# A change to a kernel

A Trainium2 kernel in raw Bass. Each change is traced through the code before it is run; then its result is given, and at the end why.

## The inputs

From the reference program:

~~~python
kernel_name = 'mk_xattn_ffn_d4_seqx_r8_367e93'
~~~

The reference program's inputs, by name, type and shape:

~~~text
x: float32 [4, 512, 128]
ctx_1024: float32 [4, 77, 128]
mask_BxS2_bf1: bool [4, 77]
mask_Bx1xSxS2_fk1: float32 [4, 1, 512, 77]
mask_BxS2_bk0: bool [4, 77]
L0_xattn_Wq: float32 [128, 128]
L0_xattn_bq: float32 [128]
L0_xattn_Wk: float32 [128, 128]
L0_xattn_bk: float32 [128]
L0_xattn_Wv: float32 [128, 128]
L0_xattn_bv: float32 [128]
L0_xattn_Wo: float32 [128, 128]
L0_xattn_bo: float32 [128]
L0_ffn_Wg: float32 [128, 8]
L0_ffn_gamma: float32 [8, 128]
L0_ffn_beta: float32 [8, 128]
L0_ffn_W1: float32 [8, 128, 512]
L0_ffn_b1: float32 [8, 512]
L0_ffn_W2: float32 [8, 512, 128]
L0_ffn_b2: float32 [8, 128]
L1_xattn_ln_x_g: float32 [128]
L1_xattn_ln_x_b: float32 [128]
L1_xattn_ln_l_g: float32 [128]
L1_xattn_ln_l_b: float32 [128]
L1_xattn_qn_g: float32 [64]
L1_xattn_kn_g: float32 [64]
L1_xattn_Wq: float32 [128, 1024]
L1_xattn_Wkv: float32 [128, 2048]
L1_xattn_Wout: float32 [1024, 128]
L1_xattn_bout: float32 [128]
L1_ffn_router_w: float32 [8, 128]
L1_ffn_actor_w1: float32 [50, 128]
L1_ffn_actor_b1: float32 [50]
L1_ffn_actor_w2: float32 [6, 50]
L1_ffn_actor_b2: float32 [6]
L1_ffn_gate_w: float32 [8, 336, 128]
L1_ffn_up_w: float32 [8, 336, 128]
L1_ffn_down_w: float32 [8, 128, 336]
L2_xattn_wq: float32 [128, 128]
L2_xattn_bq: float32 [128]
L2_xattn_wk: float32 [128, 128]
L2_xattn_bk: float32 [128]
L2_xattn_wv: float32 [128, 128]
L2_xattn_bv: float32 [128]
L2_xattn_wo: float32 [128, 128]
L2_xattn_bo: float32 [128]
L2_ffn_P_w: float32 [64, 128]
L2_ffn_U1: float32 [12, 64]
L2_ffn_U2: float32 [12, 64]
L2_ffn_U3: float32 [12, 64]
L2_ffn_W1: float32 [12, 512, 128]
L2_ffn_W2: float32 [12, 128, 512]
L2_ffn_b2: float32 [12, 128]
L3_xattn_ln_gamma: float32 [128]
L3_xattn_ln_beta: float32 [128]
L3_xattn_Wq: float32 [128, 512]
L3_xattn_Wkv: float32 [128, 1024]
L3_xattn_Wout: float32 [512, 128]
L3_ffn_router_w: float32 [128, 8]
L3_ffn_router_b: float32 [8]
L3_ffn_sw1: float32 [128, 256]
L3_ffn_sb1: float32 [256]
L3_ffn_sw2: float32 [256, 128]
L3_ffn_sb2: float32 [128]
L3_ffn_rw1: float32 [8, 128, 256]
L3_ffn_rb1: float32 [8, 256]
L3_ffn_rw2: float32 [8, 256, 128]
L3_ffn_rb2: float32 [8, 128]
~~~

## The kernel

This version passes the check below. Parts that the changes do not touch are left out, as marked.

~~~python
import math
from collections import namedtuple
from contextlib import ExitStack
import concourse.bass as bass
from concourse import mybir
F32 = mybir.dt.float32
F32R = mybir.dt.float32r
U8 = mybir.dt.uint8
U32 = mybir.dt.uint32
ALU = mybir.AluOpType
ACT = mybir.ActivationFunctionType
AX = mybir.AxisListType
P = 128
BATCH, SEQ, KEYS = 4, 512, 77
TILES = BATCH * SEQ // P
TPB = SEQ // P
HALVES = 2
NORM_EPS = 1e-5
# ... lines 19 to 23 left out
ROWS = ["L0_bv", "L0_bo", "L1_bout", "L2_bv", "L2_bo", "L3f_rb", "L1f_b2"]
class Core:
    def __init__(self, nc, ctx, dram, layers):
        self.nc, self.ctx, self.dram, self.layers = nc, ctx, dram, layers
        self.ps = ctx.enter_context(nc.psum_tensor("banks", [P, 8, 512], F32))
        self.spread = {tag: nc.dram_tensor(f"spread_{tag}", (P, P), F32).ap() for tag in ("L0f", "L1f", "L3f")}
        self.resid = self.sb(ctx, "resid", [P, TILES, P])
        self.normT = self.sb(ctx, "normT", [P, TILES * P])
# ... lines 32 to 37 left out
        self.ident = self.sb(ctx, "ident", [P, P])
        self.vecs = self.sb(ctx, "vecs", [P, NVEC])
        self.rows = self.sb(ctx, "rows", [P, len(ROWS), P])
# ... lines 41 to 44 left out
        self.count12 = self.sb(ctx, "count12", [P, 12])
    def sb(self, ctx, name, shape, dt=F32):
        return ctx.enter_context(self.nc.sbuf_tensor(f"sb_{name}", shape, dt))
    def sem(self, name):
        return self.nc.alloc_semaphore(name)
# ... lines 50 to 55 left out
        at = VECS[name][0] + i
# ... lines 57 to 65 left out
    for _ in range(n):
        pe.matmul(c.ps[:, bank, 0:P], c.ident[:], c.ident[:], start=True, stop=True)
class InOrder:
    def __init__(self, eng, sem):
        self.eng, self.sem, self.n = eng, sem, 0
    def __call__(self, ins, base=0):
        self.n += 1
        ins.then_inc(self.sem, 1)
        self.eng.wait_ge(self.sem, base + self.n)
def bcast(ap, dims):
    for i, d in enumerate(dims):
        if d is not None:
# ... lines 78 to 84 stand in the diff
    early = c.ctx.enter_context(ExitStack())
    made = LatentContext(c, early)
    with nc.Block() as block:
        @block.sync
        def _(sp):
            sp.dma_start(c.resid[:], d["x"]).then_inc(x_in, 16)
            sp.dma_start(c.ctxT[:], d["ctxT"]).then_inc(loaded, 16)
            fetch.sync(sp)
            sp.dma_start(c.rows[:], d["rows"]).then_inc(loaded, 16)
            sp.wait_ge(loaded, 32)
        @block.gpsimd
        def _(pool):
# ... lines 97 to 103 left out
            pool.affine_select(out=c.ident[:], in_=c.ident[:], compare_op=ALU.not_equal, fill=1.0, base=0,
                               pattern=[[-1, P]], channel_multiplier=1)
            step(pool.affine_select(out=c.head16[:], in_=c.head16[:], compare_op=ALU.is_ge, fill=0.0, base=0,
                                    pattern=[[-8, 16]], channel_multiplier=1))
            step(pool.affine_select(out=c.head16[:], in_=c.head16[:], compare_op=ALU.is_ge, fill=0.0, base=7,
                                    pattern=[[8, 16]], channel_multiplier=-1))
            step(pool.memset(c.pairsum[0:64, 0:64], 1.0))
# ... lines 111 to 116 stand in the diff
            made.tensor(pe)
            norm.turn(pe, 0, 1)
            norm.turn(pe, 1, 2)
        @block.scalar
        def _(act):
            made.sync(act)
            act.dma_start(c.vecs[:], d["vecs"]).then_inc(vecs_in, 16)
            made.scalar(act, vecs_in)
            norm.roots(act, 0, 3)
            norm.take(act, 0, 1)
            norm.take(act, 1, 2)
# ... lines 128 to 137 left out
class Fetch:
    def __init__(self, c, tag, turn, tiles):
        self.tile, self.sem, self.loads, at = {}, {}, [], 0
        for name, shape, loads in tiles:
# ... lines 142 to 152 left out
    def sync(self, sp):
        for tile, loaded, source in self.loads:
            sp.dma_start(tile, source).then_inc(self.sem[loaded], 16)
# ... lines 156 to 163 stand in the diff
            "stats", "mean", "work", "square", "root", "inverse", "std2"))
        self.stage, self.normT, self.high, self.low = c.norm_stage, c.normT, c.norm_high, c.norm_low
        self.order, self.steps = c.sem(f"{tag}_norm_order"), 0
        self.var_ready, self.std_ready, self.staged, self.turned, self.ready, self.parted = (c.sem(f"{tag}_norm_{n}") for n in (
            "var_ready", "std_ready", "staged", "turned", "ready", "parted"))
        self.kinds = 1 if inner_eps is None else 2
    def step(self, dve, ins):
        self.steps += 1
        ins.then_inc(self.order, 1)
        dve.wait_ge(self.order, self.steps)
    def moments(self, dve, first, last):
        c, at = self.c, slice(first * TPB, last * TPB)
        for n in range(first * TPB, last * TPB):
            ins = dve.bn_stats(self.stats[:, n, :], c.resid[:, n, :])
        self.step(dve, ins)
        me, mo = self.stats[:, at, 1], self.stats[:, at, 4]
        half, gap, spread = (self.work[:, i, at] for i in range(3))
# ... lines 181 to 185 left out
        self.step(dve, dve.scalar_tensor_tensor(out=gap, in0=gap, scalar=0.25, in1=gap, op0=ALU.mult, op1=ALU.mult))
        self.step(dve, dve.tensor_tensor(spread, spread, gap, ALU.add))
        ins = dve.tensor_scalar(self.square[:, 0, at], spread, NORM_EPS, None, ALU.add)
        if self.inner_eps is not None:
            ins = dve.tensor_scalar(self.square[:, 1, at], spread, 1.0 + self.inner_eps, NORM_EPS * self.inner_eps, ALU.mult, ALU.add)
        ins.then_inc(self.var_ready, last - first)
    def roots(self, act, first, last):
        at = slice(first * TPB, last * TPB)
        act.wait_ge(self.var_ready, last)
        act.activation(self.root[:, 0:self.kinds, at], self.square[:, 0:self.kinds, at], ACT.Sqrt).then_inc(self.std_ready, last - first)
    def scales(self, dve, first, last):
        at = slice(first * TPB, last * TPB)
        dve.wait_ge(self.std_ready, last)
        self.step(dve, dve.reciprocal(self.inverse[:, 0:self.kinds, at], self.root[:, 0:self.kinds, at]))
# ... lines 200 to 216 stand in the diff
        out = self.normT[:, b * SEQ:(b + 1) * SEQ]
        if self.gain is None:
            ins = act.activation(out, self.c.ps[:, bank, :], ACT.Copy)
        else:
            ins = act.activation(out, self.c.ps[:, bank, :], ACT.Identity, bias=self.shift, scale=self.gain)
        ins.then_inc(self.ready, 1)
    def part(self, dve, b):
        self.wait(dve, b)
        at = slice(b * SEQ, (b + 1) * SEQ)
        self.step(dve, dve.tensor_copy(self.high[:, at], self.normT[:, at]))
        dve.tensor_tensor(self.low[:, at], self.normT[:, at], self.high[:, at], ALU.subtract).then_inc(self.parted, 1)
    def wait(self, eng, b=BATCH - 1):
        eng.wait_ge(self.ready, b + 1)
    def wait_parts(self, eng, b=BATCH - 1):
        eng.wait_ge(self.parted, b + 1)
# ... lines 232 to 238 stand in the diff
    GROUP = 4
    COLS = P // GROUP if FB == 1 else D
    GROUPS = H // GROUP
    PROBS = TPB
# ... lines 243 to 246 left out
    with ExitStack() as ctx:
# ... lines 248 to 265 left out
        prob, top = c.sb(ctx, f"{tag}_prob", [P, PROBS, H * KEYS]), c.sb(ctx, f"{tag}_top", [P, HALVES, H])
# ... lines 267 to 272 left out
        keep_in, order, prepared, bias_added = (c.sem(f"{tag}_{n}") for n in ("keep_in", "order", "prepared", "bias_added"))
        k_done, kT_ready, kdiag_ready, v_done, v_clear, v_ready = (c.sem(f"{tag}_{n}") for n in (
            "k_done", "kT_ready", "kdiag_ready", "v_done", "v_clear", "v_ready"))
        q_done, q_ready, scored, masked, shifted, exped = (c.sem(f"{tag}_{n}") for n in (
            "q_done", "q_ready", "scored", "masked", "shifted", "exped"))
# ... lines 278 to 282 left out
        if split:
            K_AT, V_AT, TURN = (0,), Y, 4
            BANKS = 4
# ... lines 286 to 294 left out
        with nc.Block() as block:
            @block.sync
            def _(sp):
# ... lines 298 to 303 stand in the diff
                    pool.memset(v_all[:], 0.0).then_inc(v_clear, 1)
                def low_keys(b):
                    member = c.head16[:].rearrange("p (a g) -> p g a", g=GROUP)
                    if b == 0:
                        pool.wait_ge(k_low_ready, 1)
                    pool.tensor_tensor(kdiag_low[:, b, 0].rearrange("p (g a) k -> p g a k", g=GROUP),
                                       bcast(kT_low[:, 0, b * KEYS:(b + 1) * KEYS], [GROUP, H // GROUP, None]),
                                       bcast(member, [None, None, KEYS]), ALU.mult).then_inc(kdiag_low_ready, 1)
                def low_queries(b):
                    pool.wait_ge(q_high_ready, b + 1)
                    pool.tensor_tensor(q_low[:, b % HALVES], qT[:, b % HALVES, 0, :], q_high[:, b % HALVES], ALU.subtract).then_inc(q_low_ready, 1)
                def add_bias(b):
                    at = slice(b * TPB, (b + HALVES) * TPB)
                    pool.tensor_tensor(c.resid[:, at], c.resid[:, at], bcast(c.row(f"{tag}_bo"), [HALVES * TPB, None]), ALU.add).then_inc(bias_added, 1)
# ... lines 318 to 322 left out
                def divide(n):
                    for x in range(2):
                        pool.wait_ge(summed, n * 2 + x + 1)
                        half = slice(x * HALF, (x + 1) * HALF)
                        grid = prob[:, n % PROBS, :].rearrange("p (h k) -> p h k", h=H)[:, half]
                        pool.tensor_tensor(grid, grid, bcast(rsum[:, n % PROBS, half], [None, KEYS]), ALU.mult).then_inc(normed, 1)
# ... lines 329 to 634 left out
    def __init__(self, c, ctx, tag, width, k, tiles=TILES):
        self.c, self.width, self.k, self.tiles = c, width, k, tiles
        self.top = c.sb(ctx, f"{tag}_top", [P, tiles, 8])
        self.place = c.sb(ctx, f"{tag}_place", [P, tiles, 8], U32)
        self.placef = c.sb(ctx, f"{tag}_placef", [P, tiles, 8])
        self.hit = c.sb(ctx, f"{tag}_hit", [P, tiles, width, k])
# ... lines 641 to 658 left out
    def mark(self, dve, step):
        step(dve.tensor_tensor(self.hit[:], bcast(self.c.count12[:, 0:self.width], [self.tiles, None, self.k]),
                               bcast(self.placef[:, :, 0:self.k], [None, self.width, None]), ALU.is_equal))
    def weigh(self, dve, step, weights):
        step(dve.tensor_tensor(self.hit[:], self.hit[:], bcast(weights, [None, self.width, None]), ALU.mult))
# ... lines 664 to 666 left out
    def __init__(self, c, ctx, tag, n, tiles=TILES):
        self.c, self.n = c, n
        self.lead = c.sb(ctx, f"{tag}_lead", [P, tiles])
        self.exps = c.sb(ctx, f"{tag}_exps", [P, tiles, n])
        self.shifted, self.exped = c.sem(f"{tag}_rows_shifted"), c.sem(f"{tag}_rows_exped")
    def vector(self, dve, step, rows, lead=None):
# ... lines 673 to 677 left out
    def shift(self, dve, rows, lead):
        dve.tensor_tensor(self.exps[:], rows, bcast(lead, [None, self.n]), ALU.subtract).then_inc(self.shifted, 1)
    def divide(self, dve, step):
        dve.wait_ge(self.exped, 1)
        step(dve.tensor_reduce(self.lead[:], self.exps[:], AX.X, ALU.add))
        step(dve.reciprocal(self.lead[:], self.lead[:]))
        step(dve.tensor_tensor(self.exps[:], self.exps[:], bcast(self.lead[:], [None, self.n]), ALU.mult))
    def scalar(self, act):
        act.wait_ge(self.shifted, 1)
        act.activation(self.exps[:], self.exps[:], ACT.Exp).then_inc(self.exped, 1)
class TopTwo:
    E, FIRST = 8, 0
    CHOOSE_AT, FINISH_AT = 0, 0
    def __init__(self, c, ctx, norm, fetch):
        self.c, self.norm, self.fetch = c, norm, fetch
        self.wg = fetch.tile["wg"]
        self.rows = c.sb(ctx, "L0f_rows", [P, TILES, self.E])
        self.weight = c.sb(ctx, "L0f_weight", [P, TILES, self.E])
        self.total = c.sb(ctx, "L0f_total", [P, TILES])
        self.own = c.sb(ctx, "L0f_own", [P, P])
        self.top = TopK(c, ctx, "L0f", self.E, 2)
        self.soft = Softmax(c, ctx, "L0f", 2)
        self.scored, self.order = c.sem("L0f_scored"), c.sem("L0f_route_order")
# ... lines 701 to 705 left out
    def scalar(self, act):
        self.soft.scalar(act)
    def rank(self, dve):
        c, norm = self.c, self.norm
        self.step = step = InOrder(dve, self.order)
# ... lines 711 to 715 left out
        step = self.step
        self.soft.vector(dve, step, self.top.top[:, :, 0:2], self.top.top[:, :, 0])
        self.top.spread(dve, step, self.soft.exps[:], self.weight[:])
    def finish(self, dve):
        norm, step = self.norm, self.step
        step(dve.tensor_reduce(self.total[:], self.weight[:], AX.X, ALU.add))
        step(dve.tensor_tensor(self.total[:], self.total[:], norm.inverse[:, 0, :], ALU.mult))
    def add_own(self, dve, n):
        c, norm = self.c, self.norm
# ... lines 725 to 727 left out
    E, FIRST = 8, 0
# ... lines 729 to 732 left out
        self.c, self.fetch = c, fetch
        self.wr, self.a1, self.a2 = (fetch.tile[n] for n in ("wr", "a1", "a2"))
        self.hid = c.sb(ctx, "L1f_hid", [self.HID, TILES * P])
        self.rows = c.sb(ctx, "L1f_rows", [P, TILES, self.E])
# ... lines 737 to 739 left out
        self.top = TopK(c, ctx, "L1f", self.E, self.E)
        self.pick = TopK(c, ctx, "L1f_pick", 8, 1)
        self.soft = Softmax(c, ctx, "L1f", self.E)
        self.scored, self.order = c.sem("L1f_scored"), c.sem("L1f_route_order")
        self.hid_done, self.hid_ready = c.sem("L1f_actor_done"), c.sem("L1f_actor_ready")
# ... lines 745 to 760 left out
    def scalar(self, act):
        self.soft.scalar(act)
        for b in range(BATCH):
            act.wait_ge(self.hid_done, b + 1)
            act.activation(self.hid[:, b * SEQ:(b + 1) * SEQ], self.c.ps[0:self.HID, self.BANKS[b], :], ACT.Gelu_apprx_tanh,
                           bias=self.c.vec("L1f_b1")[0:self.HID]).then_inc(self.hid_ready, 1)
    def rank(self, dve):
        c = self.c
        self.step = step = InOrder(dve, self.order)
# ... lines 770 to 775 left out
        c, step = self.c, self.step
# ... lines 777 to 782 left out
    def finish(self, dve):
        c, step = self.c, self.step
        step(dve.tensor_tensor(self.keep[:], bcast(c.count12[:, 0:self.E], [TILES, None]),
                               bcast(self.pick.placef[:, :, 0], [None, self.E]), ALU.is_le))
        step(dve.tensor_tensor(self.keep[:], self.keep[:], self.top.top[:], ALU.mult))
        self.top.spread(dve, step, self.keep[:], self.weight[:])
class TopProbs:
    E, FIRST = 9, 1
    CHOOSE_AT, FINISH_AT = 0, 0
    def __init__(self, c, ctx, norm, fetch):
        self.c, self.fetch = c, fetch
        self.wr = fetch.tile["wr"]
        self.rows = c.sb(ctx, "L3f_rows", [P, TILES, 8])
        self.weight = c.sb(ctx, "L3f_weight", [P, TILES, 8])
        self.top = TopK(c, ctx, "L3f", 8, 2)
        self.soft = Softmax(c, ctx, "L3f", 8)
        self.scored, self.order = c.sem("L3f_scored"), c.sem("L3f_route_order")
# ... lines 800 to 804 left out
    def scalar(self, act):
        self.soft.scalar(act)
    def rank(self, dve):
        c = self.c
        self.step = step = InOrder(dve, self.order)
# ... lines 810 to 817 left out
    def finish(self, dve):
        self.top.spread(dve, self.step, self.top.top[:, :, 0:2], self.weight[:])
def dense_experts(c, norm, fetch, nxt, tag, router_kind, kind, R, F, lag):
    nc, ps = c.nc, c.ps
# ... lines 822 to 824 left out
    W1, W2 = MM * F * R, F * P
    GAIN, SHIFT = W1 + F, W1 + F + 1
    func = {"relu": ACT.Relu, "gelu": ACT.Gelu, "swiglu": ACT.Silu}[kind]
    SLOTS, HBANKS, YBANKS, SIDE = lag + 1, 4 // MM, (4, 5, 6), 7
    FIRST_PART = 2 * SEQ
    with ExitStack() as ctx:
        route = router_kind(c, ctx, norm, fetch)
        E, FIRST, TURN_AT = route.E, route.FIRST, route.FINISH_AT + 1
        STEPS = E * BATCH
        w1, w2 = (fetch.tile[n] for n in ("w1", "w2"))
        b2 = None if gated else fetch.tile["b2"]
# ... lines 836 to 843 left out
        share, total = c.sb(ctx, f"{tag}_share", [P, HALVES, SEQ]), c.sb(ctx, f"{tag}_summed", [P, BATCH, SEQ])
        w_in, wide_in = [fetch.sem["first"], fetch.sem["second"]], c.pair(f"{tag}_wide_in")
        w1_parted, w2_parted, part_order, shift_done, shift_ready = (c.sem(f"{tag}_{n}") for n in (
            "w1_parted", "w2_parted", "part_order", "shift_done", "shift_ready"))
        hid_done, gate_ready, hid_read, high_ready, hid_ready, out_done, out_read, combined = (c.sem(f"{tag}_{n}") for n in (
            "hid_done", "gate_ready", "hid_read", "high_ready", "hid_ready", "out_done", "out_read", "combined"))
        routed, weight_turned, weight_ready, stored, wide_begun, back, added, weighed = (c.sem(f"{tag}_{n}") for n in (
            "routed", "weight_turned", "weight_ready", "stored", "wide_begun", "back", "added", "weighed"))
# ... lines 852 to 855 left out
        with nc.Block() as block:
# ... lines 857 to 1064 left out
            def _(dve):
# ... lines 1066 to 1124 left out
                def finish(b):
                    dve.wait_ge(back, b + 1)
                    x = c.resid[:, b * TPB:(b + 1) * TPB, :]
                    dve.tensor_tensor(x, ps[:, b, :].rearrange("p (t d) -> p t d", t=TPB), x, ALU.add).then_inc(added, 1)
# ... lines 1129 to 1141 left out
                for s in range(STEPS):
# ... lines 1143 to 1155 left out
                    if s == route.FINISH_AT:
                        route.finish(dve)
                        dve.engine_nop().then_inc(routed, 1)
# ... lines 1159 to 1162 left out
                    if s == STEPS - 2 and nxt is not None:
                        dve.wait_ge(added, 2)
                        nxt.norm.moments(dve, 0, 2)
                        nxt.norm.scales(dve, 0, 2)
# ... lines 1167 to 1172 stand in the diff
        self.c = c
        sb = lambda name, shape, dt=F32: c.sb(ctx, f"L1_{name}", shape, dt)
# ... lines 1175 to 1177 left out
        self.ones, self.all_one, self.top_wide = sb("ones", [P, P], F32R), sb("all_one", [P, 64]), sb("top_wide", [P, P])
        self.cx, self.stage = sb("cx", [KEYS, BATCH, P]), sb("cstage", [KEYS, BATCH, P])
        self.keep, self.keepT = sb("keep", [P, BATCH, KEYS], U8), sb("keepT", [KEYS, BATCH], U8)
        self.stats, self.work = sb("cstats", [KEYS, BATCH, 6]), sb("cwork", [KEYS, 6, BATCH])
        sem = lambda name: c.sem(f"L1_{name}")
        self.ctx_in, self.keep_in, self.order, self.prepared = sem("ctx_in"), sem("keep_in"), sem("corder"), sem("prepared")
        self.var_ready, self.std_ready, self.staged, self.turned, self.ready = (sem(n) for n in ("cvar_ready", "cstd_ready", "cstaged", "cturned", "ctx_ready"))
    def sync(self, sp):
        sp.dma_start(self.cx[:], self.c.dram["ctx"]).then_inc(self.ctx_in, 16)
        sp.dma_start(self.keep[:], self.c.dram["keep_L1"]).then_inc(self.keep_in, 16)
        sp.dma_start(self.keepT[:], self.c.dram["keep_L1T"]).then_inc(self.keep_in, 16)
    def gpsimd(self, pool):
        pool.memset(self.ones[:].bitcast(F32), 1.0)
        pool.memset(self.all_one[:], 1.0)
        pool.memset(self.top_wide[:], 0.0)
# ... lines 1193 to 1197 left out
    def scalar(self, act, vecs_in):
        act.wait_ge(self.var_ready, 1)
        act.activation(self.work[:, 4, :], self.work[:, 3, :], ACT.Sqrt).then_inc(self.std_ready, 1)
        act.wait_ge(vecs_in, 16)
        act.wait_ge(self.turned, 1)
        act.activation(self.cT[:], self.c.ps[:, 0, 0:BATCH * KEYS], ACT.Identity, bias=self.c.vec("L1_xb"), scale=self.c.vec("L1_xg")).then_inc(self.ready, 1)
    def vector(self, dve, vecs_in):
        step = InOrder(dve, self.order)
# ... lines 1206 to 1209 left out
        half, gap, spread, var, std, mean = (self.work[:, i, :] for i in range(6))
# ... lines 1211 to 1236 left out
def latent_attention(c, norm, fetch, nxt, made):
    nc, ps = c.nc, c.ps
    PAIRS, D, CTX = 8, 64, KEYS + 1
    CHUNKS = TPB + 1
# ... lines 1241 to 1245 left out
    for turn in range(TURNS + 1):
# ... lines 1247 to 1253 left out
    with ExitStack() as ctx:
# ... lines 1255 to 1268 left out
        probT, total = c.sb(ctx, "L1_probT", [P, CHUNKS, 2, SEQ]), c.sb(ctx, "L1_total", [P, 2, 2, SEQ])
        rsum, mixedT = fetch.tile["rsum"], c.sb(ctx, "L1_mixedT", [P, SEQ])
        w_in, out_in, w_parted, padded = (c.sem(f"L1_{n}") for n in ("w_in", "out_in", "w_parted", "padded"))
# ... lines 1272 to 1284 left out
        O, SIDE, ELSEWHERE = ps[:, 6, :], 7, {MT: None, KC: 4, NKC: 4, VC: 4, V4: 5, Y: 6, KL: 6}
# ... lines 1286 to 1308 left out
            def _(sp):
                weights = c.dram["L1_w"].rearrange("j p w f -> p j w f")
                sp.dma_start(w_more[:], weights[:, 1:, 0:2]).then_inc(w_in, 16)
                sp.dma_start(wo[:], c.dram["L1_wo"].rearrange("j p d -> p j d")).then_inc(out_in, 16)
                nxt.fetch.sync(sp)
# ... lines 1314 to 1363 left out
                def halves(out, ones_of, moving):
                    for h in range(2):
                        last = pe.matmul(out[HEAD[h]], ones_of(h), moving(h), start=True, stop=True)
                    return last
# ... lines 1368 to 1844 left out
def mixture_addressed(c, norm, fetch, nxt):
# ... lines 1846 to 1851 left out
    with ExitStack() as ctx:
# ... lines 1853 to 1878 left out
        SIDE = 6
# ... lines 1880 to 2132 left out
def program(nc, dram, out, layers=(0, 8)):
    with ExitStack() as ctx:
# ... lines 2135 to 2137 left out
        halves = lambda name, source: [(u, ("first", "second")[u], source(d[name][u])) for u in range(HALVES)]
        flat = lambda w: w.rearrange("r f d -> r (f d)")
        plain = lambda tag, blocks: [(f"w{n}", [P, blocks * P], [(None, "w", d[f"{tag}_w{n}"])]) for n in "kvq"] + [
# ... lines 2141 to 2148 stand in the diff
                     ("wr", [P, 8], [(None, "small", d["L1f_wr"])]), ("a1", [P, 50], [(None, "small", d["L1f_a1"])]), ("a2", [50, 6], [(None, "small", d["L1f_a2"])])]),
            ("L2", plain("L2", 1) + [("masks", [P, TILES, KEYS], [(None, "mask", d["L2_mask"])])]),
            ("L2f", [("pw", [P, 64], [(None, "small", d["L2f_pw"])]), ("u", [64, 36], [(None, "small", d["L2f_u"])]), ("b2", [12, P], [(None, "small", d["L2f_b2"])]),
                     ("w1", [P, HALVES, 4 * P], halves("L2f_w1", lambda w: w))]),
            ("L3", plain("L3", 4)),
# ... lines 2154 to 2162 stand in the diff
            Norm(c, "L2f", 5, split=True),
# ... lines 2164 to 2173 stand in the diff
            lambda *stage: mixture_addressed(c, *stage),
            lambda *stage: cross_attention(c, *stage, "L3", 8, 64, 64 ** -0.5, "barred"),
            lambda *stage: dense_experts(c, *stage, "L3f", TopProbs, "gelu", P, 2, 2),
# ... lines 2177 to 2186 left out
            def _(sp):
                sp.dma_start(out, c.resid[:]).then_inc(stored, 16)
                sp.wait_ge(stored, 16)
def laid_out(i):
# ... lines 2191 to 2202 left out
    rows = np.zeros((len(ROWS), P), np.float32)
    for n, k in enumerate(["L0_xattn_bv", "L0_xattn_bo", "L1_xattn_bout", "L2_xattn_bv", "L2_xattn_bo", "L3_ffn_router_b", "L1_ffn_actor_b2"]):
        rows[n, :a[k].size] = a[k]
    E = 8
    packed = lambda w, b, *more: np.concatenate([w, b.reshape(len(b), -1, P).transpose(0, 2, 1), *(m[:, :, None] for m in more)], 2)
    both = lambda n: np.concatenate([a[f"L3_ffn_s{n}"][None], a[f"L3_ffn_r{n}"]])
    ctx = a["ctx_1024"]
    got = {
# ... lines 2211 to 2215 left out
        **{f"L0_w{n}": a[f"L0_xattn_W{n}"].T for n in "qkv"}, "L0_wo": a["L0_xattn_Wo"].T[:, None],
        **{f"L2_w{n}": a[f"L2_xattn_w{n}"].T for n in "qkv"}, "L2_wo": a["L2_xattn_wo"].T[:, None],
# ... lines 2218 to 2225 stand in the diff
        "L1f_gu": np.stack([a["L1_ffn_gate_w"].transpose(0, 2, 1), a["L1_ffn_up_w"].transpose(0, 2, 1)], 2),
        "L1f_dn": a["L1_ffn_down_w"].transpose(0, 2, 1).reshape(E, 3, 112, P).transpose(0, 2, 1, 3),
# ... lines 2228 to 2236 left out
def kernel(**inputs):
# ... lines 2238 to 2241 left out
    dram = {k: nc.dram_tensor(k, v.shape, mybir.dt.from_np(v.dtype), kind="ExternalInput").ap() for k, v in arrays.items()}
# ... lines 2243 to 2246 left out
~~~

## The check

Each version is built for the chip and then run in the instruction-level simulator with its race detector on. The run must end, and the outputs must be finite and agree with the reference within bounds. A version can fail by a data race, a semaphore race, a deadlock, NaN or inf, wrong values, a read of memory that it has not written, or a refusal by the build. The simulator fills memory that was never written with NaN and refuses most reads of bytes that still belong to an earlier tile.

## Change 1, to the kernel above

~~~diff
--- before.py
+++ after.py
@@ -78,7 +78,7 @@
             ap = ap.unsqueeze(i + 1)
     shape = [ap.shape[0]] + [s if d is None else d for d, s in zip(dims, ap.shape[1:])]
     return ap.broadcast_to(shape)
-def constants(c, norm, fetch):
+def constants(c, norm, fetch, slots):
     nc, d = c.nc, c.dram
     loaded, x_in, built, vecs_in, ident_ready = c.sem("loaded"), c.sem("x_in"), c.sem("built"), c.sem("vecs_in"), c.sem("ident_ready")
     counts = c.ctx.enter_context(nc.sbuf_tensor("counts", [P, 12], mybir.dt.int32))
@@ -111,6 +111,7 @@
             step(pool.memset(c.pairsum[64:128, 64:128], 1.0))
             pool.engine_nop().then_inc(ident_ready, 1)
             made.gpsimd(pool)
+            slots.gpsimd(pool)
         @block.tensor
         def _(pe):
             pe.wait_ge(ident_ready, 1)
@@ -156,8 +157,8 @@
     def wait(self, eng, loaded):
         eng.wait_ge(self.sem[loaded], 16 * sum(load[1] == loaded for load in self.loads))
 class Norm:
-    def __init__(self, c, tag, turn, early=3, inner_eps=None, gain=None, shift=None, split=False):
-        self.early = early
+    def __init__(self, c, tag, turn, early=3, inner_eps=None, gain=None, shift=None, split=False, rows=None):
+        self.early, self.rows = early, rows
         self.c, self.split, self.inner_eps, self.gain, self.shift = c, split, inner_eps, gain, shift
         small = c.norm_small[turn % 2]
         self.stats, self.mean, self.work, self.square, self.root, self.inverse, self.std2 = (small[n] for n in (
@@ -200,17 +201,19 @@
         if self.inner_eps is not None:
             self.step(dve, dve.tensor_tensor(self.std2[:, at], self.root[:, 1, at], self.inverse[:, 0, at], ALU.mult))
     def normalise(self, dve, b):
-        if b >= HALVES:
+        if b >= HALVES and self.rows is None:
             dve.wait_ge(self.turned, b - HALVES + 1)
         for t in range(TPB):
             n = b * TPB + t
-            ins = dve.tensor_scalar(self.stage[:, b % HALVES, t, :], self.c.resid[:, n, :], self.mean[:, n:n + 1],
+            ins = dve.tensor_scalar(self.staged_tile(b, t), self.c.resid[:, n, :], self.mean[:, n:n + 1],
                                     self.inverse[:, self.kinds - 1, n:n + 1], ALU.subtract, ALU.mult)
         ins.then_inc(self.staged, 1)
+    def staged_tile(self, b, t):
+        return self.stage[:, b % HALVES, t, :] if self.rows is None else self.rows.staged(b)[:, t, :]
     def turn(self, pe, b, bank):
         pe.wait_ge(self.staged, b + 1)
         for t in range(TPB):
-            ins = pe.transpose(self.c.ps[:, bank, t * P:(t + 1) * P], self.stage[:, b % HALVES, t, :], self.c.ident[:])
+            ins = pe.transpose(self.c.ps[:, bank, t * P:(t + 1) * P], self.staged_tile(b, t), self.c.ident[:])
         ins.then_inc(self.turned, 1)
     def take(self, act, b, bank):
         act.wait_ge(self.turned, b + 1)
@@ -232,7 +235,7 @@
     def parts(self, a, e):
         return self.high[:, a:e], self.low[:, a:e]
 Following = namedtuple("Following", "norm fetch")
-def cross_attention(c, norm, fetch, nxt, tag, H, D, score_scale, mask):
+def cross_attention(c, norm, fetch, nxt, tag, H, D, score_scale, mask, slots=None):
     nc, ps = c.nc, c.ps
     FB = H * D // P
     HB = H // FB
@@ -298,6 +301,8 @@
                 if mask == "barred":
                     sp.dma_start(keep[:], c.dram[f"{tag}_mask"]).then_inc(keep_in, 16)
                 nxt.fetch.sync(sp)
+                if slots is not None:
+                    slots.sync(sp)
             @block.gpsimd
             def _(pool):
                 if biased:
@@ -1167,6 +1172,301 @@
                         nxt.norm.normalise(dve, 0)
                         nxt.norm.normalise(dve, 1)
                 finish(BATCH - 1)
+                dve.wait_ge(added, BATCH)
+SLOT = P
+BLOCKS = (2 * BATCH * SEQ + 8 * (SLOT - 1)) // SLOT
+WIDE = P + 2
+DEST = BATCH * SEQ + 1
+class Slots:
+    def __init__(self, c, ctx, fetch):
+        nc = c.nc
+        self.rows = fetch.tile["rows"]
+        self.zero = c.sb(ctx, "L0f_zero", [P, WIDE])
+        self.blocks = nc.dram_tensor("L0f_blocks", (BLOCKS * SLOT, WIDE), F32).ap()
+        self.results = nc.dram_tensor("L0f_results", (2 * DEST, P), F32).ap()
+        self.cleared = c.sem("L0f_cleared")
+    def staged(self, b):
+        return self.rows[:, b * TPB:(b + 1) * TPB, 0:P]
+    def gpsimd(self, pool):
+        pool.memset(self.zero[:], 0.0)
+    def sync(self, sp):
+        sp.dma_start(self.blocks.rearrange("(n p) w -> p n w", p=P), bcast(self.zero[:], [BLOCKS, None])).then_inc(self.cleared, 16)
+def sparse_experts(c, norm, fetch, nxt, slots):
+    nc, ps = c.nc, c.ps
+    E, F, BUFS, WBUFS, TALL = 8, 4, 4, 3, BATCH * SEQ // SLOT
+    W1, W2 = F * P + 6, F * P
+    BIAS, GAIN, SHIFT = F * P, F * P + F, F * P + F + 1
+    FACTS = F + 2
+    SCORES, RANKS, SHIFTS = 7, 6, 5
+    XBANKS, HBANKS, YBANKS, BACKS = (0, 1), (2, 3), (4, 5), (6, 7)
+    with ExitStack() as ctx:
+        I32 = mybir.dt.int32
+        sb = lambda name, shape, dt=F32: c.sb(ctx, f"L0f_{name}", shape, dt)
+        sem = lambda name: c.sem(f"L0f_{name}")
+        wg, b2 = (fetch.tile[n] for n in ("wg", "b2"))
+        w1, both = sb("w1", [P, E, W1]), sb("both", [P, WBUFS, W1 + W2])
+        rows, total, own = sb("scores", [P, TILES, E]), sb("total", [P, TILES]), sb("own", [P, P])
+        top, soft = TopK(c, ctx, "L0f", E, 2), Softmax(c, ctx, "L0f", 2)
+        before, ones = sb("before", [P, P]), sb("ones", [P, P])
+        counts = sb("counts", [P, 3, E + TILES, E])
+        counted = counts[:, 2, E:]
+        numbers, number = sb("numbers", [P, BLOCKS + TILES], I32), sb("number", [P, BLOCKS + TILES])
+        block_no, token_no = number[:, 0:BLOCKS], number[:, BLOCKS:]
+        lower, limit = sb("lower", [P, E, E]), sb("limit", [P, TALL])
+        filled, shifted = sb("filled", [P, E, TALL]), sb("shifted", [P, E, E])
+        blocks_of, begin, end = sb("blocks_of", [P, E]), sb("begin", [P, E]), sb("end", [P, E])
+        spot, chosen, slot = sb("spot", [P, TILES, E]), sb("chosen", [P, TILES, 2, E]), sb("slot", [P, TILES, 2])
+        slot_no = sb("slot_no", [P, TILES, 2], I32)
+        expert, expert_no, mine = sb("expert", [P, BLOCKS]), sb("expert_no", [P, BLOCKS], I32), sb("mine", [P, BLOCKS, E])
+        facts, facts_all, fact = sb("facts", [P, FACTS, E]), sb("facts_all", [P, BLOCKS, FACTS, E]), sb("fact", [P, BLOCKS, FACTS])
+        later_rows = sb("later_rows", [P, TILES, WIDE])
+        got = sb("got", [P, BUFS, WIDE])
+        share, dest = sb("share", [P, BLOCKS]), sb("dest", [P, BLOCKS], I32)
+        x, hid, y, out = sb("x", [P, 2, SLOT]), sb("hid", [P, 2, F, SLOT]), sb("y", [P, 2, SLOT]), sb("out", [P, BUFS, P])
+        returned = sb("returned", [P, 2, TILES, P])
+        built, numbered, w_in, copied = sem("built"), sem("numbered"), sem("w_in"), sem("copied")
+        scored, order, shift_done, counts_ready, ranked, placed, tabled, dealt = (sem(n) for n in (
+            "scored", "route_order", "shift_done", "counts_ready", "ranked", "placed", "tabled", "dealt"))
+        both_in = [sem(f"both_in{i}") for i in range(WBUFS)]
+        got_in = [sem(f"got_in{i}") for i in range(BUFS)]
+        sent = [sem(f"sent{i}") for i in range(BUFS)]
+        x_turned, x_ready, hid_done, hid_ready, noted, out_done, y_ready, back, out_ready = (sem(n) for n in (
+            "x_turned", "x_ready", "hid_done", "hid_ready", "noted", "out_done", "y_ready", "back", "out_ready"))
+        back_in, added = [sem(f"back_in{b}") for b in range(BATCH)], sem("added")
+        with nc.Block() as block:
+            @block.sync
+            def _(sp):
+                def load_both(j):
+                    if j >= WBUFS:
+                        sp.wait_ge(out_done, j - WBUFS + 1)
+                    e = sp.value_load(expert_no[0:1, j:j + 1], min_val=0, max_val=E - 1)
+                    sp.dma_start(both[:, j % WBUFS], c.dram["L0f_both"][bass.ds(e, 1)].rearrange("e p w -> p (e w)")).then_inc(both_in[j % WBUFS], 16)
+                sp.dma_start(w1[:], c.dram["L0f_both"][:, :, 0:W1].rearrange("e p w -> p e w")).then_inc(w_in, 16)
+                nxt.fetch.sync(sp)
+                sp.wait_ge(tabled, 1)
+                for j in range(WBUFS):
+                    load_both(j)
+                sp.wait_ge(dealt, 16 * 2 * TILES)
+                for j in range(BLOCKS):
+                    if j >= BUFS:
+                        sp.wait_ge(x_turned, j - BUFS + 1)
+                        sp.wait_ge(noted, j - BUFS + 1)
+                    sp.dma_start(got[:, j % BUFS], slots.blocks[j * SLOT:(j + 1) * SLOT]).then_inc(got_in[j % BUFS], 16)
+                    if j >= BUFS and j - BUFS + WBUFS < BLOCKS:
+                        load_both(j - BUFS + WBUFS)
+                for j in range(BLOCKS - BUFS + WBUFS, BLOCKS):
+                    load_both(j)
+                for i in range(BUFS):
+                    sp.wait_ge(sent[i], 16 * len(range(i, BLOCKS, BUFS)))
+                for b in range(BATCH):
+                    for k in range(2):
+                        at = k * DEST + 1 + b * SEQ
+                        sp.dma_start(returned[:, k, b * TPB:(b + 1) * TPB], slots.results[at:at + SEQ].rearrange("(t p) d -> p t d", p=P)).then_inc(back_in[b], 16)
+            @block.gpsimd
+            def _(pool):
+                pool.iota(numbers[:, 0:BLOCKS], pattern=[[1, BLOCKS]], base=0, channel_multiplier=0)
+                pool.iota(numbers[:, BLOCKS:], pattern=[[P, TILES]], base=1, channel_multiplier=1).then_inc(built, 1)
+                pool.memset(ones[:], 1.0)
+                pool.memset(before[:], 1.0).then_inc(built, 1)
+                pool.wait_ge(built, 2)
+                pool.tensor_copy(number[:], numbers[:]).then_inc(numbered, 1)
+                pool.affine_select(out=before[:], in_=before[:], compare_op=ALU.is_ge, fill=0.0, base=-1,
+                                   pattern=[[1, P]], channel_multiplier=-1).then_inc(numbered, 1)
+                pool.wait_ge(slots.cleared, 16)
+                pool.wait_ge(copied, 1)
+                pool.wait_ge(placed, 1)
+                for n in range(TILES):
+                    for k in range(2):
+                        pool.indirect_dma_start(out=slots.blocks, out_offset=bass.IndirectOffsetOnAxis(ap=slot_no[:, n, k:k + 1], axis=0),
+                                                in_=(slots.rows, later_rows)[k][:, n, :], in_offset=None).then_inc(dealt, 16)
+                for j in range(BLOCKS):
+                    pool.wait_ge(out_ready, j + 1)
+                    pool.indirect_dma_start(out=slots.results, out_offset=bass.IndirectOffsetOnAxis(ap=dest[:, j:j + 1], axis=0),
+                                            in_=out[:, j % BUFS, :], in_offset=None).then_inc(sent[j % BUFS], 16)
+            @block.tensor
+            def _(pe):
+                norm.turn(pe, 2, 0)
+                norm.turn(pe, 3, 1)
+                norm.wait(pe)
+                fetch.wait(pe, "small")
+                for n in range(TILES):
+                    last = pe.matmul(ps[:, SCORES, n * E:(n + 1) * E], c.normT[:, n * P:(n + 1) * P], wg[:], start=True, stop=True)
+                last.then_inc(scored, 1)
+                pe.wait_ge(w_in, 16)
+                for e in range(E):
+                    for f in range(F):
+                        last = pe.matmul(ps[:, SHIFTS, f * E + e:f * E + e + 1], w1[:, e, f * P:(f + 1) * P], w1[:, e, SHIFT:SHIFT + 1], start=True, stop=True)
+                last.then_inc(shift_done, 1)
+                pe.wait_ge(numbered, 2)
+                pe.wait_ge(counts_ready, 1)
+                pe.matmul(ps[:, RANKS, 0:P], before[:], counted.rearrange("p n e -> p (n e)"), start=True, stop=False)
+                pe.matmul(ps[:, RANKS, 0:P], ones[:], counts[:, 1, E - 1:E - 1 + TILES].rearrange("p n e -> p (n e)"), start=False, stop=True)
+                pe.matmul(ps[:, RANKS, P:P + E], ones[:], counts[:, 1, E - 1 + TILES, :], start=True, stop=True).then_inc(ranked, 1)
+                def turn_rows(j):
+                    pe.wait_ge(got_in[j % BUFS], 16 * (j // BUFS + 1))
+                    if j >= 2:
+                        pe.wait_ge(x_ready, j - 1)
+                    pe.transpose(ps[:, XBANKS[j % 2], 0:SLOT], got[:, j % BUFS, 0:P], c.ident[:]).then_inc(x_turned, 1)
+                def hidden(j):
+                    pe.wait_ge(x_ready, j + 1)
+                    pe.wait_ge(both_in[j % WBUFS], 16 * (j // WBUFS + 1))
+                    if j >= 2:
+                        pe.wait_ge(hid_ready, (j - 1) * F)
+                    for f in range(F):
+                        pe.matmul(ps[:, HBANKS[j % 2], f * SLOT:(f + 1) * SLOT], both[:, j % WBUFS, f * P:(f + 1) * P], x[:, j % 2, :],
+                                  start=True, stop=True).then_inc(hid_done, 1)
+                def result(j):
+                    if j >= 2:
+                        pe.wait_ge(y_ready, j - 1)
+                    for f in range(F):
+                        pe.wait_ge(hid_ready, j * F + f + 1)
+                        last = pe.matmul(ps[:, YBANKS[j % 2], 0:SLOT], both[:, j % WBUFS, W1 + f * P:W1 + (f + 1) * P], hid[:, j % 2, f, :],
+                                         start=(f == 0), stop=(f == F - 1))
+                    last.then_inc(out_done, 1)
+                def turn_result(j):
+                    pe.wait_ge(y_ready, j + 1)
+                    if j >= 2:
+                        pe.wait_ge(out_ready, j - 1)
+                    pe.transpose(ps[:, BACKS[j % 2], 0:P], y[:, j % 2, :], c.ident[:]).then_inc(back, 1)
+                turn_rows(0)
+                turn_rows(1)
+                hidden(0)
+                for j in range(BLOCKS):
+                    if j + 2 < BLOCKS:
+                        turn_rows(j + 2)
+                    if j + 1 < BLOCKS:
+                        hidden(j + 1)
+                    result(j)
+                    if j > 0:
+                        turn_result(j - 1)
+                turn_result(BLOCKS - 1)
+                nxt.norm.turn(pe, 0, 0)
+                nxt.norm.turn(pe, 1, 1)
+            @block.scalar
+            def _(act):
+                act.preload_act_table_set("sqrt_and_others")
+                norm.roots(act, norm.early, BATCH)
+                norm.take(act, 2, 0)
+                norm.take(act, 3, 1)
+                act.activation(later_rows[:, :, 0:P], slots.rows[:, :, 0:P], ACT.Copy).then_inc(copied, 1)
+                soft.scalar(act)
+                def take_rows(j):
+                    act.wait_ge(x_turned, j + 1)
+                    if j >= 2:
+                        act.wait_ge(hid_done, (j - 1) * F)
+                    act.activation(x[:, j % 2, :], ps[:, XBANKS[j % 2], 0:SLOT], ACT.Copy, scale=fact[:, j, F + 1:F + 2]).then_inc(x_ready, 1)
+                def activate(j):
+                    if j >= 2:
+                        act.wait_ge(out_done, j - 1)
+                    for f in range(F):
+                        act.wait_ge(hid_done, j * F + f + 1)
+                        act.activation(hid[:, j % 2, f, :], ps[:, HBANKS[j % 2], f * SLOT:(f + 1) * SLOT], ACT.Relu, bias=fact[:, j, f:f + 1]).then_inc(hid_ready, 1)
+                act.wait_ge(tabled, 2)
+                take_rows(0)
+                take_rows(1)
+                activate(0)
+                for j in range(BLOCKS):
+                    if j + 2 < BLOCKS:
+                        take_rows(j + 2)
+                    if j + 1 < BLOCKS:
+                        activate(j + 1)
+                act.preload_act_table_set("sqrt_and_others")
+                nxt.norm.roots(act, 0, 2)
+                nxt.norm.take(act, 0, 0)
+                nxt.norm.take(act, 1, 1)
+            @block.vector
+            def _(dve):
+                step = InOrder(dve, order)
+                norm.moments(dve, norm.early, BATCH)
+                dve.memset(counts[:], 0.0)
+                dve.tensor_tensor(lower[:], bcast(c.count12[:, 0:E], [E, None]), bcast(c.count12[:, 0:E], [None, E]), ALU.is_lt)
+                norm.scales(dve, norm.early, BATCH)
+                norm.normalise(dve, 2)
+                norm.normalise(dve, 3)
+                dve.wait_ge(numbered, 1)
+                dve.tensor_scalar(limit[:], block_no[:, 0:TALL], float(SLOT), None, ALU.mult)
+                dve.tensor_copy(slots.rows[:, :, P + 1], token_no)
+                dve.tensor_scalar(later_rows[:, :, P + 1], token_no, float(DEST), None, ALU.add)
+                dve.wait_ge(scored, 1)
+                step(dve.tensor_tensor(rows[:], ps[:, SCORES, 0:TILES * E].rearrange("p (n e) -> p n e", n=TILES), bcast(norm.std2[:], [None, E]), ALU.mult))
+                top.find(dve, step, rows)
+                soft.shift(dve, top.top[:, :, 0:2], top.top[:, :, 0])
+                top.mark(dve, step)
+                step(dve.tensor_reduce(counted, top.hit[:], AX.X, ALU.add))
+                for gap, old, new in ((1, 2, 0), (2, 0, 1), (4, 1, 0), (8, 0, 1)):
+                    step(dve.tensor_tensor(counts[:, new, E:], counts[:, old, E:], counts[:, old, E - gap:E - gap + TILES], ALU.add))
+                dve.engine_nop().then_inc(counts_ready, 1)
+                soft.divide(dve, step)
+                dve.tensor_copy(slots.rows[:, :, P], soft.exps[:, :, 0])
+                dve.tensor_copy(later_rows[:, :, P], soft.exps[:, :, 1])
+                dve.wait_ge(ranked, 1)
+                step(dve.tensor_tensor(filled[:], bcast(ps[:, RANKS, P:P + E], [None, TALL]), bcast(limit[:], [E, None]), ALU.is_gt))
+                step(dve.tensor_reduce(blocks_of[:], filled[:], AX.X, ALU.add))
+                step(dve.tensor_tensor(shifted[:], lower[:], bcast(blocks_of[:], [E, None]), ALU.mult))
+                step(dve.tensor_reduce(begin[:], shifted[:], AX.X, ALU.add))
+                step(dve.scalar_tensor_tensor(out=spot[:], in0=bcast(begin[:], [TILES, None]), scalar=float(SLOT),
+                                              in1=ps[:, RANKS, 0:P].rearrange("p (n e) -> p n e", n=TILES), op0=ALU.mult, op1=ALU.add))
+                step(dve.tensor_tensor(chosen[:], top.hit[:].rearrange("p n e k -> p n k e"), bcast(spot[:], [None, 2, None]), ALU.mult))
+                step(dve.tensor_reduce(slot[:], chosen[:], AX.X, ALU.add))
+                dve.tensor_copy(slot_no[:], slot[:]).then_inc(placed, 1)
+                step(dve.tensor_tensor(end[:], begin[:], blocks_of[:], ALU.add))
+                step(dve.tensor_tensor(mine[:], bcast(end[:], [BLOCKS, None]), bcast(block_no, [None, E]), ALU.is_le))
+                step(dve.tensor_reduce(expert[:], mine[:], AX.X, ALU.add))
+                step(dve.tensor_scalar(expert[:], expert[:], float(E - 1), None, ALU.min))
+                dve.tensor_copy(expert_no[:], expert[:]).then_inc(tabled, 1)
+                dve.wait_ge(w_in, 16)
+                dve.wait_ge(shift_done, 1)
+                dve.tensor_tensor(facts[:, 0:F, :], ps[:, SHIFTS, 0:F * E].rearrange("p (f e) -> p f e", e=E),
+                                  w1[:, :, BIAS:BIAS + F].rearrange("p e f -> p f e"), ALU.add)
+                dve.tensor_copy(facts[:, F, :], b2[:])
+                dve.tensor_copy(facts[:, F + 1, :], w1[:, :, GAIN])
+                step(dve.tensor_tensor(mine[:], bcast(expert[:], [None, E]), bcast(c.count12[:, 0:E], [BLOCKS, None]), ALU.is_equal))
+                step(dve.tensor_tensor(facts_all[:], bcast(mine[:], [None, FACTS, None]), bcast(facts[:], [BLOCKS, None, None]), ALU.mult))
+                dve.tensor_reduce(fact[:], facts_all[:], AX.X, ALU.add).then_inc(tabled, 1)
+                step(dve.tensor_reduce(total[:], soft.exps[:], AX.X, ALU.add))
+                step(dve.tensor_tensor(total[:], total[:], norm.inverse[:, 0, :], ALU.mult))
+                for n in range(TILES):
+                    step(dve.tensor_scalar(own[:], c.resid[:, n, :], norm.mean[:, n:n + 1], total[:, n:n + 1], ALU.subtract, ALU.mult))
+                    step(dve.tensor_tensor(c.resid[:, n, :], c.resid[:, n, :], own[:], ALU.add))
+                def note(j):
+                    dve.wait_ge(got_in[j % BUFS], 16 * (j // BUFS + 1))
+                    dve.tensor_copy(share[:, j:j + 1], got[:, j % BUFS, P:P + 1])
+                    dve.tensor_copy(dest[:, j:j + 1], got[:, j % BUFS, P + 1:P + 2]).then_inc(noted, 1)
+                def add_bias(j):
+                    dve.wait_ge(out_done, j + 1)
+                    if j >= 2:
+                        dve.wait_ge(back, j - 1)
+                    dve.tensor_scalar(y[:, j % 2, :], ps[:, YBANKS[j % 2], 0:SLOT], fact[:, j, F:F + 1], None, ALU.add).then_inc(y_ready, 1)
+                def weigh(j):
+                    dve.wait_ge(back, j + 1)
+                    if j >= BUFS:
+                        dve.wait_ge(sent[j % BUFS], 16 * (j // BUFS))
+                    dve.tensor_scalar(out[:, j % BUFS], ps[:, BACKS[j % 2], 0:P], share[:, j:j + 1], None, ALU.mult).then_inc(out_ready, 1)
+                dve.wait_ge(tabled, 2)
+                note(0)
+                for j in range(BLOCKS):
+                    if j + 1 < BLOCKS:
+                        note(j + 1)
+                    add_bias(j)
+                    if j > 0:
+                        dve.wait_ge(noted, j)
+                        weigh(j - 1)
+                dve.wait_ge(noted, BLOCKS)
+                weigh(BLOCKS - 1)
+                def finish(b):
+                    dve.wait_ge(back_in[b], 32)
+                    at = slice(b * TPB, (b + 1) * TPB)
+                    step(dve.tensor_tensor(c.resid[:, at], c.resid[:, at], returned[:, 0, at], ALU.add))
+                    dve.tensor_tensor(c.resid[:, at], c.resid[:, at], returned[:, 1, at], ALU.add).then_inc(added, 1)
+                finish(0)
+                finish(1)
+                dve.wait_ge(added, 2)
+                nxt.norm.moments(dve, 0, 2)
+                nxt.norm.scales(dve, 0, 2)
+                nxt.norm.normalise(dve, 0)
+                nxt.norm.normalise(dve, 1)
+                finish(2)
+                finish(3)
                 dve.wait_ge(added, BATCH)
 class LatentContext:
     def __init__(self, c, ctx):
@@ -2141,8 +2441,7 @@
             ("wo", [P, blocks, P], [(None, "w", d[f"{tag}_wo"])])]
         fetches = [Fetch(c, tag, i, tiles) for i, (tag, tiles) in enumerate((
             ("L0", plain("L0", 1)),
-            ("L0f", [("w1", [P, HALVES, 4 * P + 6], halves("L0f_w1", lambda w: w)), ("w2", [P, HALVES, 4 * P], halves("L0f_w2", flat)),
-                     ("wg", [P, 8], [(None, "small", d["L0f_wg"])]), ("b2", [P, 8], [(None, "small", d["L0f_b2"])])]),
+            ("L0f", [("rows", [P, TILES, WIDE], []), ("wg", [P, 8], [(None, "small", d["L0f_wg"])]), ("b2", [P, 8], [(None, "small", d["L0f_b2"])])]),
             ("L1", [("first", [P, 2, P], [(None, "first", weights[:, 0, 0:2])]), ("values", [P, 8, P], [(None, "values", weights[:, :, 2])]),
                     ("rsum", [P, SEQ], [])]),
             ("L1f", [("w1", [P, HALVES, 2 * 336], halves("L1f_gu", lambda w: w.rearrange("d g f -> d (g f)"))), ("w2", [112, HALVES, 3 * P], halves("L1f_dn", flat)),
@@ -2154,9 +2453,10 @@
             ("L3f", [("w1", [P, HALVES, 2 * P + 2], halves("L3f_w1", lambda w: w)), ("w2", [P, HALVES, 2 * P], halves("L3f_w2", flat)),
                      ("wr", [P, 8], [(None, "small", d["L3f_wr"])]), ("b2", [P, 9], [(None, "small", d["L3f_b2"])])]),
         ))]
+        slots = Slots(c, ctx, fetches[1])
         norms = [
             Norm(c, "L0", 0),
-            Norm(c, "L0f", 1, inner_eps=1e-6, split=True),
+            Norm(c, "L0f", 1, inner_eps=1e-6, rows=slots),
             Norm(c, "L1", 2, early=2, inner_eps=1e-5, gain=c.vec("L1_lg"), shift=c.vec("L1_lb"), split=True),
             Norm(c, "L1f", 3, early=2, split=True),
             Norm(c, "L2", 4, early=2),
@@ -2164,10 +2464,10 @@
             Norm(c, "L3", 6, inner_eps=1e-5, gain=c.vec("L3_g"), shift=c.vec("L3_b")),
             Norm(c, "L3f", 7, split=True),
         ]
-        made, early = constants(c, norms[layers[0]], fetches[layers[0]])
+        made, early = constants(c, norms[layers[0]], fetches[layers[0]], slots)
         steps = [
-            lambda *stage: cross_attention(c, *stage, "L0", 16, 8, 8 ** -0.5, None),
-            lambda *stage: dense_experts(c, *stage, "L0f", TopTwo, "relu", P, 4, 2),
+            lambda *stage: cross_attention(c, *stage, "L0", 16, 8, 8 ** -0.5, None, slots),
+            lambda *stage: sparse_experts(c, *stage, slots),
             lambda *stage: latent_attention(c, *stage, made),
             lambda *stage: dense_experts(c, *stage, "L1f", Sampled, "swiglu", 112, 3, 2),
             lambda *stage: cross_attention(c, *stage, "L2", 16, 8, 8 ** -0.5, "scaled"),
@@ -2218,8 +2518,9 @@
         "L2_mask": a["mask_Bx1xSxS2_fk1"].reshape(TILES, P, KEYS).transpose(1, 0, 2),
         "keep_L1": np.broadcast_to(a["mask_BxS2_bf1"], (P, BATCH, KEYS)), "keep_L1T": a["mask_BxS2_bf1"].T,
         "L3_mask": np.broadcast_to(a["mask_BxS2_bk0"], (P, BATCH, KEYS)),
-        "L0f_wg": a["L0_ffn_Wg"], "L0f_w1": packed(a["L0_ffn_W1"], a["L0_ffn_b1"], a["L0_ffn_gamma"], a["L0_ffn_beta"]), "L0f_b2": a["L0_ffn_b2"].T,
-        "L0f_w2": a["L0_ffn_W2"].reshape(E, 4, P, P).transpose(0, 2, 1, 3),
+        "L0f_wg": a["L0_ffn_Wg"], "L0f_b2": a["L0_ffn_b2"].T,
+        "L0f_both": np.concatenate([packed(a["L0_ffn_W1"], a["L0_ffn_b1"], a["L0_ffn_gamma"], a["L0_ffn_beta"]),
+                                    a["L0_ffn_W2"].reshape(E, 4, P, P).transpose(0, 2, 1, 3).reshape(E, P, 4 * P)], 2),
         "L1_w": np.stack([a["L1_xattn_Wq"].reshape(P, 8, P), a["L1_xattn_Wkv"][:, :1024].reshape(P, 8, P), a["L1_xattn_Wkv"][:, 1024:].reshape(P, 8, P)], 2).transpose(1, 0, 2, 3),
         "L1_wo": a["L1_xattn_Wout"].reshape(8, P, P),
         "L1f_wr": a["L1_ffn_router_w"].T, "L1f_a1": a["L1_ffn_actor_w1"].T, "L1f_a2": a["L1_ffn_actor_w2"].T,
~~~

### Trace

1. Hunks in order.
- `constants` takes `slots`; its GpSimd block ends with `slots.gpsimd(pool)`, a memset of the new SBUF tile `zero` [128, 130].
- `Norm` gains `rows`; with it set, `normalise` drops the `turned` wait and writes `rows[:, b*4+t, 0:128]`, and `turn` reads there.
- `cross_attention` for L0 issues `slots.sync(sp)`: a DMA from `zero` into DRAM `blocks`, incrementing `cleared` by 16.
- New `Slots` and `sparse_experts`: `BLOCKS` = (4096 + 1016) // 128 = 39, `WIDE` = 130, `DEST` = 2049; banks 0 to 7; about 30 new semaphores; indirect scatters on GpSimd.
- The L0f fetch list loses `w1` and `w2` and gains `rows` with no loads; the L0f norm loses `split`; the host packs `L0f_both`.

2. `zero`. `pool.memset(self.zero[:], 0.0)` carries no increment, and the DMA in `slots.sync` has no wait. The two sit in different `nc.Block()` scopes. There may be a barrier at block ends. The Trainium skill does not say; this stays open and minor. The scatter waits `pool.wait_ge(slots.cleared, 16)`.

3. Staging in `rows`. Each batch has its own four tiles, so no slot is reused and the dropped `turned` wait guarded nothing here. The ScalarE copy into `later_rows[:, :, 0:P]` follows `norm.take(act, 3, 1)`, which waits `turned` >= 4, and `turn(pe, 3, 1)` waits `staged` >= 4. All 16 tiles are written by then. Whether the L0 attention still calls `norm.part` for the next norm is in lines left out.

4. GpSimd setup. The first `iota` has no increment; the second and the `before` memset bring `built` to 2. `tensor_copy(number, numbers)` follows `wait_ge(built, 2)`. Each core handles its own 16 partitions in both instructions, so the first iota's columns raise at most a possible same-engine complaint.

5. `numbered`. Two instructions increment it: the copy (1) and the `affine_select` (2). VectorE waits >= 1 and reads `number`. Both increments come from one queue, whose order the Trainium skill, "TensorE: Matmul & The Clock Gate", gives as strict FIFO per Q7 core. The printed `InOrder` pattern never leaves two increments outstanding, but `hid_done`-style counters wait on partial counts from a single engine. TensorE waits >= 2 before reading `before` and `ones`; `ones` was memset ahead of the `built` wait. Acceptable.

6. VectorE neighbours before routing. `dve.memset(counts[:], 0.0)` and the `lower` write have no increment, but the `step` waits in `scales` and later follow them before `counted` is written. `limit` is read at `filled`, many steps later. The prefix passes read columns `E - gap` onward, at least 0, from zeroed padding. `counts_ready` is posted after a `step` wait.

7. Columns 128 and 129 of `rows` and `later_rows`. The copies of `soft.exps` carry no increment, but several `step` waits follow, then `placed` on the `slot_no` copy. The scatter waits `placed` >= 1 and `copied` >= 1. ScalarE writes columns 0:128 only, so the writes are disjoint.

8. Bank 6. The third rank matmul has `start=True` on columns 128:136 after the first group closed. The Trainium skill, "PSUM — Partial Sum Buffer", says such a start clears the written-bits and leaves the data, so columns 0:128 keep their sums. The same holds for the single-shot matmuls in banks 7 and 5. Banks 6 and 7 are rewritten by `turn_result`, after `y_ready`, which follows all routing reads on VectorE. Bank 5 is rewritten by `result(1)`, behind `hid_ready`, behind `tabled` >= 2.

9. `tabled`. Value 1 comes from the `expert_no` copy, value 2 from the `fact` reduce. SP waits 1, ScalarE and VectorE wait 2. The three `facts` writes have no increment; the `mine` step lies between them and the `facts_all` read. The rewrite of `mine` follows the stepped reduce that read it.

10. Slot scatter. Slots are `begin*128` plus a rank, unique per token and choice; the block total is at most 39. SP waits `dealt` >= 512, the full count of 32 DMAs, before reading `blocks`. The 32 scatters each name all of `blocks` as destination, with disjoint rows at run time.

11. Main loop, SP. For j = 4: waits `x_turned` >= 1 and `noted` >= 1, reloads `got` slot 0, then `load_both(3)` waits `out_done` >= 1. `result(0)` needs only `turn_rows(2)` and `hidden(1)` before it. At TensorE trip 1, `turn_rows(3)` is loaded, `hidden(2)` uses slot 2. At trip 2, `turn_rows(4)` needs got 4 (issued) and `hidden(3)` needs both 3. Last: j = 38 loads both 37, and the tail `range(38, 39)` loads 38. No cycle. ScalarE and VectorE slot waits (`hid_done`, `out_done`, `back`, `sent`) each name block j − 2 or j − 4 correctly; `weigh(j-1)` follows `wait_ge(noted, j)`.

12. Result scatter. Who fills the unused rows of `blocks`? Only the `zero` DMA. There are 39 × 128 = 4992 rows and 4096 are dealt, so 896 rows keep column 129 at 0. `note` copies that column into `dest[:, j]`, so each unused row has destination 0, while tokens start at `base=1`. Row 0 of `results` is therefore written 896 times, at most 128 per DMA, so by at least 7 different scatters.

13. Are those scatters ordered? The GpSimd loop waits only `out_ready` >= j + 1. `out_ready` for block j rests on `sent[j % 4]` for block j − 4, so scatter j is ordered after j − 4 but not after j − 1, j − 2 or j − 3. With 7 or more padded blocks among four residues mod 4, the trailing empty blocks (39 is the worst-case total) are consecutive and each writes row 0 in full. The Trainium skill, "DMA: Bandwidth & Descriptors", states that DMAs on one queue are not ordered in their writes, and that a repeated index within one scatter leaves one arbitrary writer. Two unordered DMA writes to the same 512 bytes of DRAM follow. The values there are zeros and `returned` reads from row 1 upward, so the output is unaffected; the overlap itself is a write-write race.

14. Remaining places. SP waits every `sent[i]` in full (160, 160, 160, 144) before reading `results`; `back_in[b]` is waited at 32, its full count. Rows 1 to 2048 and 2050 to 4097 are all written. SBUF growth is about 16 KiB for `w1`, 12 for `both`, 16 for `returned`, 8 for `later_rows`, 7 for `facts_all`; the total cannot be formed. `act.activation(..., ACT.Copy, scale=fact[...])` uses a pointer scale with Copy; whether the builder accepts it, or the semaphore count, is not shown.

15. Weighing. A build refusal would come first but no printed line makes it certain. The counts close with no deadlock, and the values appear right. The unordered scatters onto row 0 of `results` occur for any routing, which ranks them above the possible complaints in steps 2, 4 and 5. The forecast is a data race.

Verdict before the run: it fails with a data race (chance of passing: 30 in 100).

### Result

The version failed with a data race.

~~~text
PsumBankConflict: PSUM bank conflict (core 0): Activation READ(banks) and the earlier PE WRITE(banks) both use PSUM bank 2, partitions 0-31, and nothing orders them: the earlier instruction is PE instruction #854 and engine Activation is only synchronized with PE instructions through #851.
Prior Instruction I-2916 :  PE Matmult out=[dt.float32@banks_set+1408:[[4096, 128], [1, 128]]] in=[dt.float32@sb_L0f_x_set:[[256, 128], [1, 128]], dt.float32@sb_L0f_both_set+384:[[3090, 128], [1, 128]]] start_tensor_calc=True stop_tensor_calc=True tile_size=(128, 128) tile_position=(0, 0)  update:S[L0f_hid_done]++1
Current Instruction I-3785 : ACT Activation wait:S[L0f_hid_done]>=1 out=[dt.float32@sb_L0f_hid_set:[[1024, 128], [1, 128]]] in=[dt.float32@banks_set+1024:[[4096, 128], [1, 128]], dt.float32@sb_L0f_fact_set:[[234, 128], [1, 1]], 1, 0] func=ActivationFunctionType.Relu  update:S[L0f_hid_ready]++1
~~~

## Trying a fix

The message names bank 2 on partitions 0-31: an ACT read, the Relu with wait `hid_done` >= 1, against PE instruction #854, with ACT synchronized only through #851. `hidden(0)` writes `HBANKS[0]`, bank 2, with F = 4 matmuls, each incrementing `hid_done`. The output offset 1408 is 1024 + 384, so #854 is f = 3 and #851 is f = 0. The new `activate` waits `j * F + f + 1` inside its loop, which releases the first read while three later matmuls may still write other columns of that bank. Disjoint columns do not help; the Trainium skill, "PSUM — Partial Sum Buffer", makes bank and quadrant the unit of collision. One repair is to make every read wait for the block's last matmul, at `(j + 1) * F`. Moving that wait ahead of the loop keeps the bank layout. The other printed banks of the new routine, outside `HBANKS`, signal on their last write.

~~~diff
--- before.py
+++ after.py
@@ -1359,6 +1359,6 @@
                     if j >= 2:
                         act.wait_ge(out_done, j - 1)
+                    act.wait_ge(hid_done, (j + 1) * F)
                     for f in range(F):
-                        act.wait_ge(hid_done, j * F + f + 1)
                         act.activation(hid[:, j % 2, f, :], ps[:, HBANKS[j % 2], f * SLOT:(f + 1) * SLOT], ACT.Relu, bias=fact[:, j, f:f + 1]).then_inc(hid_ready, 1)
                 act.wait_ge(tabled, 2)
~~~

With `hid_done` at `(j + 1) * F`, all four matmuls of block j have finished before ScalarE reads their bank, and `hidden(j + 2)` already waits for all four `hid_ready` increments of block j before rewriting it. `hidden(j)` never waits for its own block's `hid_ready`, so no cycle forms. The total of increments is unchanged. The main risk is a fault hidden until now: unordered result scatters sharing row 0 of `results`, from step 13, or values not yet compared. Chance of passing: 62 in 100.

The patched version failed with a data race.

~~~text
RaceCondition: Single-core race (core 0)
WRITE(L0f_results) without proper synchronization with prior op WRITE(L0f_results) that updates L0f_sent3 to 80, but this WRITE only waited on L0f_sent3 >= 64 since its last clear or decrement (64 increments before that are not counted). Both are SDMA packets (numbered per (queue, engine) ring, over the whole run, in the order their producers registered them): prior is packets on SWDGE queue 0 (qPoolDynamic) engines 9,10,11,12,13,14,15 (#51 on engine 0); current is packets on SWDGE queue 0 (qPoolDynamic) engines 1,2,3,4,5,6,7,8,9,10,11,12,13,14,15 (#54 on engine 0): the two DMAs spray these by [cut]
[cut]
~~~

### A second try, on top of the first

The bank 2 conflict is gone; a second fault that it hid, the one step 13 of the trace described, now shows. The rest of the message is cut. Its prior op writes `results` and raises `L0f_sent3` to 80, the fifth increment of 16, so it is scatter j = 19. Packet #51 agrees: 32 dealing scatters and 19 result scatters come first. The current op, #54, is then likely j = 22. GpSimd issues it after `out_ready` >= 23, while `weigh(19)` had waited `sent[3]` only to 64, scatter 15. Unused rows of `blocks` keep destination 0, so both blocks write row 0 of `results`, and no queue order holds between writes. A wait of each scatter for its predecessor's full count orders them. A wait beside the issue on GpSimd orders every pair, without altering destinations or the DRAM layout.

~~~diff
--- before.py
+++ after.py
@@ -1282,4 +1282,6 @@
                 for j in range(BLOCKS):
                     pool.wait_ge(out_ready, j + 1)
+                    if j > 0:
+                        pool.wait_ge(sent[(j - 1) % BUFS], 16 * ((j - 1) // BUFS + 1))
                     pool.indirect_dma_start(out=slots.results, out_offset=bass.IndirectOffsetOnAxis(ap=dest[:, j:j + 1], axis=0),
                                             in_=out[:, j % BUFS, :], in_offset=None).then_inc(sent[j % BUFS], 16)
~~~

Scatter j now starts after scatter j - 1 has landed in full, so by chaining all 39 writes are ordered. The counts are exact: the semaphore of j - 1 rises again only at scatter j + 3, issued after this wait. A landed scatter depends on nothing later, so no deadlock arises. Repeated zeros on row 0 inside one scatter remain and are never read back. The risk left is a further hidden race in the closing part, or wrong values. Chance of passing: 72 in 100.

The patched version passed the check.

The pass confirms both causes: neither fault is reported and the outputs agree, though the patched version was not run on a chip. The wait cures the race between scatters but orders more than needed, since scatters without unused rows share no destination. It gives up the overlap of result scatters. The first patch gives up overlap within a block. Distinct destinations for unused rows would be another place to mend. The first hunk alone was run and left the second fault; no run tested the second hunk alone.

## Why change 1 failed

The deciding rule for the first fault is per bank and 32-partition quadrant, not per address. It comes from the PSUM skill page cited in step 8. By that page a chip is harmed too: such overlap raises `PSUM_COLLISION`, and colliding reads mostly return wrong data. Before the change none of these lines existed; L0f ran through `dense_experts`.

The second fault rests on the rule in step 13: a later write on one ring is not ordered after an earlier write, and nothing is ordered across engines. A wait for the earlier scatter's full count separates them. The race is real, but the shared writes are zeros to row 0, which nothing reads, so they leave the output as it is in either order. The added wait satisfies the check without changing any value that the kernel uses.

The trace in hindsight. The verdict was right, but the first run failed by a cause the trace had missed. Step 11 checked slot-reuse waits and cycles but never traced the per-`f` wait in `activate`; step 8 skipped `HBANKS`. Steps 12 and 13 named a real fault, which the first one hid and the run of the first try reported.

Step 15 is false in "occur for any routing": seven experts of 513 rows and one of 505 fill all 39 blocks, leaving padded blocks at least four apart, hence ordered.

Step 1 is false in "about 30 new semaphores": `Slots` and `sparse_experts` allocate 38 by name, besides the two inside `Softmax`. Step 2 rested on a guessed barrier, step 3 on left-out lines. The runs settle step 14: the build accepted the pointer scale, the semaphores and the space.

To carry over. Where several matmuls fill column slices of one PSUM bank and another engine waits on a per-slice count, check that no write to the bank and 32-partition quadrant being read can run during the read: either the read waits for the last write, or each later write waits for the read. Disjoint columns do not separate the two engines. Where padding rows share one dump row, check that each scatter onto it is ordered after every earlier scatter onto it.
